# A change to a kernel

A Trainium2 kernel in Tile for eight cores. Each change is traced through the code before it is run; then its result is given, and at the end why.

## The inputs

From the reference program:

~~~python
kernel_name = 'mk_xattn_ffn_d1_seqx_r4_e6dd6f'
~~~

The reference program's inputs, by name, type and shape, before any split over the cores:

~~~text
x: bfloat16 [32, 128, 512]
ctx_2048: bfloat16 [32, 128, 512]
mask_Bx1xSxS_fk0: bfloat16 [32, 1, 128, 128]
L0_xattn_Wq: bfloat16 [512, 512]
L0_xattn_Wk: bfloat16 [512, 512]
L0_xattn_Wv: bfloat16 [512, 512]
L0_xattn_Wo: bfloat16 [512, 512]
L0_xattn_gate: bfloat16 [1, 32, 1, 1]
L0_ffn_router_w: bfloat16 [8, 512]
L0_ffn_w1: bfloat16 [8, 704, 512]
L0_ffn_w2: bfloat16 [8, 512, 352]
~~~

## The kernel

This version passes the check below.

~~~python
import numpy as np
from contextlib import ExitStack
from concourse import mybir
import concourse.bass as bass
from concourse.replica_groups import get_cc_xor_peer_info
BF = mybir.dt.bfloat16
F32 = mybir.dt.float32
ACT = mybir.ActivationFunctionType
ALU = mybir.AluOpType
AX = mybir.AxisListType
ENG = mybir.EngineType
GROUP = [list(range(8))]
ALLC = ("core_a", "core_b", "hbm")
MT = [(0, 128), (128, 128), (256, 96)]
def input_shard_spec():
    return {
        "x": (ALLC, None, None),
        "ctx_2048": (ALLC, None, None),
        "mask_Bx1xSxS_fk0": (ALLC, None, None, None),
        "L0_ffn_w1": (ALLC, None, None),
        "L0_ffn_w2": (ALLC, None, None),
    }
def _consts():
    inv = 1.0 / 10000.0 ** (np.arange(0, 16, 2, dtype=np.float32) / 16)
    f = np.outer(np.arange(128, dtype=np.float32), inv).astype(np.float32)
    c, s = np.cos(f), np.sin(f)
    cos = np.concatenate([c, c], -1)
    sin = np.concatenate([-s, s], -1)
    rope = np.stack([cos * 0.25, sin * 0.25, cos, sin], 1).astype(np.float32)
    ident = np.eye(128, dtype=np.float32)
    sel = np.zeros((8, 8, 128), np.float32)
    for e in range(8):
        sel[e, e] = 1.0
    return rope, ident, sel
def kernel(tc, ins, outs):
    nc = tc.nc
    x, ctx, mask = ins["x"], ins["ctx_2048"], ins["mask_Bx1xSxS_fk0"]
    out = outs[0]
    rope_np, ident_np, sel_np = _consts()
    rope_d = nc.inline_tensor(rope_np.reshape(128, 64), "rope_c")
    ident_d = nc.inline_tensor(ident_np, "ident_c")
    sel_d = nc.inline_tensor(sel_np.reshape(8, 1024), "sel_c")
    with ExitStack() as es:
        P1 = es.enter_context(tc.sbuf_pool(name="const", bufs=1))
        W3 = es.enter_context(tc.sbuf_pool(name="work3", bufs=4))
        ea = ExitStack()
        PA = ea.enter_context(tc.sbuf_pool(name="attn", bufs=1))
        WK = ea.enter_context(tc.sbuf_pool(name="work", bufs=2))
        WB = ea.enter_context(tc.sbuf_pool(name="workb", bufs=1))
        PSU = es.enter_context(tc.psum_pool(name="psu", bufs=6))
        PSO = es.enter_context(tc.psum_pool(name="pso", bufs=2))
        def sc():
            return PSU.tile([128, 512], F32, name="sc", tag="u")
        def pm():
            return PSU.tile([128, 512], F32, name="pm", tag="u")
        def pmb():
            return PSU.tile([128, 1024], BF, name="pmb", tag="u")
        epsb = P1.tile([128, 1], F32, name="epsb")
        nc.vector.memset(epsb[:], 1e-5)
        xs = PA.tile([128, 4, 512], BF, name="xs")
        cs = PA.tile([128, 4, 512], BF, name="cs")
        wq = PA.tile([128, 4, 512], BF, name="wq")
        wk = PA.tile([128, 4, 512], BF, name="wk")
        wv = PA.tile([128, 4, 512], BF, name="wv")
        wo = PA.tile([128, 4, 512], BF, name="wo")
        ident = P1.tile([128, 128], BF, name="ident")
        gt = PA.tile([128, 32], BF, name="gt")
        rope = PA.tile([128, 4, 16], F32, name="rope")
        ms = PA.tile([128, 4, 128], BF, name="ms")
        w1 = PA.tile([128, 6, 512], BF, name="w1")
        w2 = PA.tile([128, 4, 352], BF, name="w2")
        w1d, w2d = ins["L0_ffn_w1"], ins["L0_ffn_w2"]
        wr = lambda n: ins[n].rearrange("(k p) n -> p k n", p=128)
        nc.sync.dma_start(xs[:, 0, :], x[0, :, :])
        nc.gpsimd.dma_start(ident[:], ident_d[:])
        nc.scalar.dma_start(wq[:], wr("L0_xattn_Wq"))
        nc.sync.dma_start(cs[:, 0, :], ctx[0, :, :])
        nc.sync.dma_start(wk[:], wr("L0_xattn_Wk"))
        nc.sync.dma_start(rope[:].rearrange("p a b -> p (a b)"), rope_d[:])
        nc.scalar.dma_start(wv[:], wr("L0_xattn_Wv"))
        nc.sync.dma_start(gt[:], ins["L0_xattn_gate"].rearrange("o h a b -> o (h a b)").broadcast_to([128, 32]))
        nc.sync.dma_start(ms[:], mask.rearrange("b o q k -> q (b o) k"))
        for b in range(1, 4):
            nc.sync.dma_start(xs[:, b, :], x[b, :, :])
            nc.sync.dma_start(cs[:, b, :], ctx[b, :, :])
        for g in range(2):
            for m, (o, n) in enumerate(MT):
                nc.sync.dma_start(w1[:n, g * 3 + m, :], w1d[0, g * 352 + o : g * 352 + o + n, :])
        nc.scalar.dma_start(w2[:], w2d.rearrange("o (a p) i -> p (o a) i", p=128))
        nc.scalar.dma_start(wo[:], wr("L0_xattn_Wo"))
        sel = P1.tile([8, 8, 128], BF, name="sel")
        nc.gpsimd.dma_start(sel[:].rearrange("p a b -> p (a b)"), sel_d[:])
        rw = PA.tile([8, 512], BF, name="rw")
        nc.sync.dma_start(rw[:], ins["L0_ffn_router_w"][:, :])
        gts = PA.tile([128, 32], F32, name="gts")
        nc.scalar.activation(gts[:], gt[:], ACT.Tanh)
        nc.scalar.preload_act_table_set("natural_log_exp_and_others")
        NB = 2
        QA, KA, AKA, VA, AVA = [], [], [], [], []
        for i in range(NB):
            q = PA.tile([128, 32, 32], BF, name=f"qa{i}")
            nc.vector.memset(q[:], 0.0)
            nc.vector.memset(q[:, :, 16:17], 1.0)
            k = PA.tile([128, 32, 32], BF, name=f"ka{i}")
            nc.vector.memset(k[:], 0.0)
            ak = PA.tile([128, 32, 32], BF, name=f"aka{i}")
            nc.vector.memset(ak[:], 0.0)
            nc.vector.memset(ak[:, :, 17:19], 1.0)
            v = PA.tile([128, 32, 17], BF, name=f"va{i}")
            nc.gpsimd.memset(v[:], 1.0)
            av = PA.tile([128, 32, 17], BF, name=f"ava{i}")
            nc.gpsimd.memset(av[:], 1.0)
            QA.append(q); KA.append(k); AKA.append(ak); VA.append(v); AVA.append(av)
        x2 = P1.tile([128, 4, 512], F32, name="x2")
        h2T = P1.tile([128, 4, 512], BF, name="h2T")
        cwT = P1.tile([8, 512], BF, name="cwT")
        negM = PA.tile([128, 4], F32, name="negM")
        mk = PA.tile([128, 4], BF, name="mk")
        rcs = PA.tile([128, 4, 4, 2, 8], F32, name="rcs")
        def rstd(mv, n):
            rs = WK.tile([128, n], F32, name=f"rs{n}")
            nc.scalar.activation(rs[:], mv[:, :, 1], ACT.Ln, bias=epsb[:])
            nc.scalar.activation(rs[:], rs[:], ACT.Exp, scale=-0.5)
            return rs
        def stats(mv, i, src):
            st = WK.tile([128, 6], F32, name="st")
            nc.vector.bn_stats(st[:], src)
            nc.vector.bn_aggr(mv[:, i, :], st[:])
        def norm(dst, src, mv, rs, i):
            nc.vector.tensor_scalar(dst, src, mv[:, i, 0:1], rs[:, i : i + 1], ALU.subtract, ALU.mult)
        def transpose4(dst, src, eng):
            pt = pmb()
            for k in range(4):
                nc.tensor.transpose(pt[:, k * 128 : k * 128 + 128], src[:, k * 128 : k * 128 + 128], ident[:])
            v = pt[:, :512].rearrange("p (k t) -> p k t", k=4)
            if eng == "act":
                nc.scalar.copy(dst, v)
            else:
                nc.vector.tensor_copy(dst, v)
        def proj(xT, w):
            p = pm()
            for k in range(4):
                nc.tensor.matmul(p[:], xT[:, k, :], w[:, k, :], start=(k == 0), stop=(k == 3))
            return p
        def transposeG(dst, src, g0, g1):
            pt = pmb()
            for g in range(g0, g1):
                nc.tensor.transpose(pt[:, (g - g0) * 128 : (g - g0) * 128 + 128], src[:, g * 4 : g * 4 + 4, :].rearrange("p a b -> p (a b)"), ident[:])
            nc.vector.tensor_copy(dst, pt[:, : (g1 - g0) * 128].rearrange("p (g t) -> p g t", t=128))
        def rope_mul(p, c, s):
            qs = WK.tile([128, 32, 16], BF, name="qs")
            nc.scalar.copy(qs[:].rearrange("p h d -> p (h d)"), p[:])
            t1 = WK.tile([128, 32, 16], BF, name="t1")
            t2 = WK.tile([128, 32, 16], BF, name="t2")
            for hf in range(2):
                nc.gpsimd.tensor_tensor(
                    t2[:, :, hf * 8 : hf * 8 + 8], qs[:, :, (1 - hf) * 8 : (1 - hf) * 8 + 8],
                    rope[:, s : s + 1, hf * 8 : hf * 8 + 8].broadcast_to([128, 32, 8]), ALU.mult)
            nc.gpsimd.tensor_tensor(t1[:], qs[:], rope[:, c : c + 1, :].broadcast_to([128, 32, 16]), ALU.mult)
            return t1, t2
        def masks():
            pt = pmb()
            for b in range(4):
                nc.tensor.transpose(pt[:, b * 128 : b * 128 + 128], ms[:, b, :], ident[:])
            nc.vector.tensor_reduce(mk[:], pt[:, :512].rearrange("p (b q) -> p b q", b=4), AX.X, ALU.max)
            nc.vector.tensor_reduce(negM[:], ms[:], AX.X, ALU.max)
            nc.vector.tensor_scalar(negM[:], negM[:], -1.0, None, ALU.mult)
        state = {}
        hs = PA.tile([128, 4, 512], BF, name="hs")
        def ln1(b0, b1):
            n = b1 - b0
            mv = WK.tile([128, n, 2], F32, name=f"mv{n}")
            for i in range(n):
                stats(mv, i, xs[:, b0 + i, :])
            rs = rstd(mv, n)
            for i in range(n):
                norm(hs[:, b0 + i, :], xs[:, b0 + i, :], mv, rs, i)
        def front(b):
            i = b % NB
            Q, K, AK = QA[i], KA[i], AKA[i]
            hT = WK.tile([128, 4, 128], BF, name="hT")
            cT = WK.tile([128, 4, 128], BF, name="cT")
            KT = WK.tile([128, 2, 8, 128], BF, name="KT")
            QT = WK.tile([128, 8, 128], BF, name="QT")
            QT2 = WK.tile([128, 8, 128], BF, name="QT2")
            m = WK.tile([128, 8, 4], F32, name="m")
            hi = WK.tile([128, 32], BF, name="hi")
            state[b] = (KT, QT, QT2)
            transpose4(hT[:], hs[:, b, :], "act")
            yield
            p = proj(hT, wq)
            tq = rope_mul(p, 0, 1)
            yield
            transpose4(cT[:], cs[:, b, :], "dve")
            yield
            p = proj(hT, wk)
            tk = rope_mul(p, 2, 3)
            yield
            p = proj(cT, wk)
            nc.scalar.copy(AK[:, :, 0:16], p[:].rearrange("p (h d) -> p h d", d=16))
            yield
            nc.vector.tensor_tensor(Q[:, :, 0:16], tq[0][:], tq[1][:], ALU.add)
            p = proj(hT, wv)
            nc.scalar.copy(VA[i][:, :, 0:16], p[:].rearrange("p (h d) -> p h d", d=16))
            yield
            transposeG(KT[:, 1, :, :], AK, 0, 8)
            yield
            transposeG(QT[:], Q, 0, 8)
            yield
            def smax(g4, j2):
                ts = [sc(), sc()]
                for a in range(4):
                    for dj in range(2):
                        j = j2 + dj
                        nc.tensor.matmul(ts[dj][:, a * 128 : a * 128 + 128], QT[32 * j : 32 * j + 16, g4 + a, :],
                                         KT[32 * j : 32 * j + 16, 1, g4 + a, :], start=True, stop=True, skip_group_check=True)
                for dj in range(2):
                    nc.vector.tensor_reduce(m[:, g4 : g4 + 4, j2 + dj], ts[dj][:].rearrange("p (a k) -> p a k", a=4), AX.X, ALU.max)
            def mslots(h0):
                mm = m[:].rearrange("p g j -> p (g j)")[:, h0 : h0 + 16]
                hh = hi[:, h0 : h0 + 16]
                nc.vector.tensor_scalar(hh, mm, -1.0, None, ALU.mult)
                nc.vector.tensor_copy(Q[:, h0 : h0 + 16, 17], hh)
                nc.vector.scalar_tensor_tensor(Q[:, h0 : h0 + 16, 18], mm, -1.0, hh, ALU.mult, ALU.subtract)
            smax(0, 0)
            yield
            p = proj(cT, wv)
            nc.scalar.copy(AVA[i][:, :, 0:16], p[:].rearrange("p (h d) -> p h d", d=16))
            yield
            smax(0, 2)
            mslots(0)
            yield
            nc.vector.tensor_tensor(K[:, :, 0:16], tk[0][:], tk[1][:], ALU.add)
            nc.vector.tensor_copy(K[:, :, 16:17], mk[:, b : b + 1].unsqueeze(2).broadcast_to([128, 32, 1]))
            transposeG(KT[:, 0, :, :], K, 0, 8)
            yield
            smax(4, 0)
            yield
            transposeG(QT2[:, 0:4, :], Q, 0, 4)
            yield
            smax(4, 2)
            mslots(16)
            yield
            transposeG(QT2[:, 4:8, :], Q, 4, 8)
            yield
        atts = {}
        def back(b):
            i = b % NB
            KT, QT, QT2 = state[b]
            att = WK.tile([128, 512], BF, name="att")
            atts[b] = att
            def scores(u, s):
                ts = [sc(), sc()]
                kc = (17, 19)[s]
                qq = (QT, QT2)[s]
                g4, j2 = (u // 2) * 4, (u % 2) * 2
                for a in range(4):
                    for k in range(2):
                        j = j2 + k
                        g = g4 + a
                        c = a * 128
                        nc.tensor.matmul(ts[k][:, c : c + 128], KT[32 * j : 32 * j + kc, s, g, :],
                                         qq[32 * j : 32 * j + kc, g, :], start=True, stop=True, skip_group_check=True)
                ps = []
                for k in range(2):
                    pT = W3.tile([128, 4, 128], BF, name="pT")
                    nc.scalar.activation(pT[:].rearrange("p a k -> p (a k)"), ts[k][:], ACT.Exp,
                                         bias=(negM[:, b : b + 1] if s == 0 else 0.0))
                    ps.append(pT)
                return ps
            def av(O, u, s, ps):
                vv = (VA, AVA)[s][i]
                g4, j2 = (u // 2) * 4, (u % 2) * 2
                for k in range(2):
                    for a in range(4):
                        nc.tensor.matmul(O[:, s, a * 2 + k, :], ps[k][:, a, :], vv[:, (g4 + a) * 4 + j2 + k, :],
                                         start=True, stop=True, skip_group_check=True)
            def finish(O, u):
                g4, j2 = (u // 2) * 4, (u % 2) * 2
                rc = rcs[:, b, u, :, :]
                nc.vector.reciprocal(rc, O[:, :, :, 16])
                rv = rc[:, 1, :].rearrange("p (a k) -> p a k", k=2)
                nc.vector.tensor_tensor(rv, rv, gts[:].rearrange("p (g j) -> p g j", j=4)[:, g4 : g4 + 4, j2 : j2 + 2], ALU.mult)
                o1 = WK.tile([128, 2, 8, 16], F32, name="o1")
                nc.vector.tensor_tensor(o1[:], O[:, :, :, 0:16], rc.unsqueeze(3).broadcast_to([128, 2, 8, 16]), ALU.mult)
                ov_ = att[:].rearrange("p (g j d) -> p g j d", j=4, d=16)[:, g4 : g4 + 4, j2 : j2 + 2, :]
                of = o1[:].rearrange("p s (a k) d -> p s a k d", k=2)
                nc.gpsimd.tensor_tensor(ov_, of[:, 0], of[:, 1], ALU.add)
            prev = None
            O = None
            for u in range(4):
                for s in range(2):
                    ps = scores(u, s)
                    yield
                    if prev is not None:
                        av(*prev)
                        if prev[2] == 1:
                            finish(prev[0], prev[1])
                    if s == 0:
                        Ot = PSO.tile([128, 512], F32, name="O")
                        O = Ot[:, :272].rearrange("p (s h d) -> p s h d", s=2, d=17)
                    prev = (O, u, s, ps)
            yield
            av(*prev)
            finish(prev[0], prev[1])
        def tail(b):
            att = atts[b]
            aT = WK.tile([128, 4, 128], BF, name="aT")
            transpose4(aT[:], att, "act")
            yield
            p = proj(aT, wo)
            nc.vector.tensor_tensor(x2[:, b, :], p[:], xs[:, b, :], ALU.add)
            mv = WK.tile([128, 1, 2], F32, name="mv1")
            stats(mv, 0, x2[:, b, :])
            rs = rstd(mv, 1)
            yield
            h2 = WK.tile([128, 512], BF, name="h2")
            norm(h2[:], x2[:, b, :], mv, rs, 0)
            yield
            tsl = slice(b * 128, b * 128 + 128)
            transpose4(h2T[:, :, tsl], h2, "act")
            yield
            p = pm()
            for k in range(4):
                nc.tensor.matmul(p[:, :8], h2T[:, k, tsl], rT[:, k, :], start=(k == 0), stop=(k == 3))
            lg = WK.tile([128, 8], F32, name="lg")
            nc.vector.tensor_copy(lg[:], p[:, :8])
            tp = WK.tile([128, 8], F32, name="tp")
            nc.vector.max(tp[:], lg[:])
            nm = WK.tile([128, 1], F32, name="nm")
            nc.vector.tensor_scalar(nm[:], tp[:, 0:1], -1.0, None, ALU.mult)
            ex = WK.tile([128, 8], F32, name="ex")
            nc.scalar.activation(ex[:], lg[:], ACT.Exp, bias=nm[:])
            yield
            nc.vector.scalar_tensor_tensor(ex[:], lg[:], tp[:, 1:2], ex[:], ALU.is_ge, ALU.mult)
            sm = WK.tile([128, 1], F32, name="sm")
            nc.vector.tensor_reduce(sm[:], ex[:], AX.X, ALU.add)
            nc.vector.reciprocal(sm[:], sm[:])
            cw = WK.tile([128, 8], BF, name="cw")
            nc.vector.tensor_scalar(cw[:], ex[:], sm[:], None, ALU.mult)
            yield
            pt = pmb()
            nc.tensor.transpose(pt[:8, :128], cw[:], ident[:])
            nc.vector.tensor_copy(cwT[:, tsl], pt[:8, :128])
            yield
        def run(*gens):
            gens = [[g, n, 0] for g, n in gens]
            while gens:
                g = min(gens, key=lambda t: (t[2] + 0.5) / t[1])
                try:
                    next(g[0])
                    g[2] += 1
                except StopIteration:
                    gens.remove(g)
        mine = PA.tile([128, 4352], BF, name="mine")
        every = P1.tile([128, 8, 4352], BF, name="every")
        rT = PA.tile([128, 4, 8], BF, name="rT")
        def weights():
            w1t = mine[:, 0:2816].rearrange("p (k c) -> p k c", k=4)
            w2t = mine[:, 2816:4352].rearrange("p (m c) -> p m c", m=3)
            nc.vector.memset(w2t[96:128, 2, :], 0.0)
            for k in range(4):
                pt = pmb()
                c = 0
                for g in range(2):
                    for m, (o, n) in enumerate(MT):
                        nc.tensor.transpose(pt[:, c : c + n], w1[:n, g * 3 + m, k * 128 : k * 128 + 128], ident[:n, :n])
                        c += n
                nc.vector.tensor_copy(w1t[:, k, :], pt[:, :704])
            for m, (o, n) in enumerate(MT):
                pt = pmb()
                for a in range(4):
                    nc.tensor.transpose(pt[:n, a * 128 : a * 128 + 128], w2[:, a, o : o + n], ident[:])
                nc.vector.tensor_copy(w2t[:n, m, :], pt[:n, :512])
            with tc.collective(replica_groups=GROUP, shared_outs=[every[:]], sems=1) as cc:
                (recv,) = cc.sems
                cc.remote_dma_broadcast_einops(every[:], mine[:], remote_sem=recv, repeat="R p f -> S p R f")
                cc.wait_inc(recv, 16, acquire=[every[:]])
            pt = pmb()
            for k in range(4):
                nc.tensor.transpose(pt[:, k * 8 : k * 8 + 8], rw[:, k * 128 : k * 128 + 128], ident[:8, :8])
            nc.vector.tensor_copy(rT[:].rearrange("p k e -> p (k e)"), pt[:, :32])
        NF, NBK, NT = 16, 9, 6
        ln1(0, 1)
        masks()
        run((front(0), NF))
        weights()
        ln1(1, 4)
        run((front(1), NF), (back(0), NBK))
        run((front(2), NF), (back(1), NBK), (tail(0), NT))
        run((front(3), NF), (back(2), NBK), (tail(1), NT))
        run((back(3), NBK), (tail(2), NT))
        run((tail(3), NT))
        ea.close()
        PA = es.enter_context(tc.sbuf_pool(name="moe", bufs=1))
        WK = es.enter_context(tc.sbuf_pool(name="work2", bufs=2))
        acts = PA.tile([128, 24, 512], BF, name="acts")
        for e in range(8):
            ew1 = every[:, e, 0:2816].rearrange("p (k c) -> p k c", k=4)
            p = pm()
            nc.tensor.matmul(p[:], sel[:, e, :], cwT[:], start=True, stop=True)
            cb = WK.tile([128, 512], BF, name="cb")
            nc.scalar.copy(cb[:], p[:])
            for m, (o, n) in enumerate(MT):
                pg, pu = sc(), sc()
                for k in range(4):
                    nc.tensor.matmul(pg[:n, :], ew1[:, k, o : o + n], h2T[:, k, :], start=(k == 0), stop=(k == 3))
                for k in range(4):
                    nc.tensor.matmul(pu[:n, :], ew1[:, k, 352 + o : 352 + o + n], h2T[:, k, :], start=(k == 0), stop=(k == 3))
                sg = W3.tile([128, 512], BF, name="sg")
                nc.scalar.activation(sg[:n, :], pg[:n, :], ACT.Silu)
                tu = W3.tile([128, 512], BF, name="tu")
                nc.vector.tensor_tensor(tu[:n, :], sg[:n, :], pu[:n, :], ALU.mult)
                nc.vector.tensor_tensor(acts[:n, e * 3 + m, :], tu[:n, :], cb[:n, :], ALU.mult)
        ov = PA.tile([128, 4, 512], BF, name="ov")
        full = PA.tile([128, 4, 8, 512], BF, name="full")
        outv = out.rearrange("(r t) p n -> t p r n", r=8)
        with tc.collective(replica_groups=GROUP, shared_outs=[full[:]], sems=4) as cc:
            for t in range(4):
                p = pm()
                for e in range(8):
                    ew2 = every[:, e, 2816:4352].rearrange("p (m c) -> p m c", m=3)
                    for m, (o, n) in enumerate(MT):
                        nc.tensor.matmul(p[:], acts[:n, e * 3 + m, t * 128 : t * 128 + 128], ew2[:n, m, :],
                                         start=(e == 0 and m == 0), stop=(e == 7 and m == 2))
                nc.vector.tensor_tensor(ov[:, t, :], p[:], x2[:, t, :], ALU.add)
                send_chunk(tc, cc, t, full, ov, outv)
def send_chunk(tc, cc, t, full, ov, outv):
    nc = tc.nc
    for arm in tc.SwitchCoreId([ENG.Pool, ENG.SP], n=128):
        r = arm.logical % 8
        if r == 0:
            if t == 0:
                cc.wait_entry_barrier(synchronizes=[full[:]])
            total = 0
            for p in range(1, 8):
                pi = get_cc_xor_peer_info(arm.logical + p, p, node_id_4=arm.node_id_4)
                total += bin(pi.peer_dma_mask).count("1")
            cc.wait_inc(cc.sems[t], total, acquire=[full[:]])
            nc.sync.dma_start(outv[t, :, 0, :], ov[:, t, :])
            nc.sync.dma_start(outv[t, :, 1:8, :], full[:, t, 1:8, :])
        else:
            pi = get_cc_xor_peer_info(arm.logical, r, node_id_4=arm.node_id_4)
            cc.remote_dma(full[:, t, r, :], ov[:, t, :], remote_sem=cc.sems[t], pid=pi.peer_pid,
                          routing_id=pi.peer_routing_id, dma_engine_mask=pi.peer_dma_mask)
~~~

## The check

Each version is built for the chip and then run in the instruction-level simulator with its race detector on. The run must end, and the outputs must be finite and agree with the reference within bounds. A version can fail by a data race, a semaphore race, a deadlock, NaN or inf, wrong values, a read of memory that it has not written, or a refusal by the build. The simulator fills memory that was never written with NaN and refuses most reads of bytes that still belong to an earlier tile. Tile gives a tile its slot at its first write; tiles of one tag take their slots in the order in which the code first writes them, while other ready work may be reordered; a deadlock over slots is found when the kernel is built.

## Change 1, to the kernel above

~~~diff
--- before.py
+++ after.py
@@ -1,4 +1,5 @@
 import numpy as np
+import ml_dtypes
 from contextlib import ExitStack
 from concourse import mybir
 import concourse.bass as bass
@@ -30,8 +31,9 @@
     ident = np.eye(128, dtype=np.float32)
     sel = np.zeros((8, 8, 128), np.float32)
     for e in range(8):
-        sel[e, e] = 1.0
-    return rope, ident, sel
+        sel[e, e] = 0.5
+    bf = ml_dtypes.bfloat16
+    return rope, ident.astype(bf), sel.astype(bf)
 def kernel(tc, ins, outs):
     nc = tc.nc
     x, ctx, mask = ins["x"], ins["ctx_2048"], ins["mask_Bx1xSxS_fk0"]
@@ -42,11 +44,12 @@
     sel_d = nc.inline_tensor(sel_np.reshape(8, 1024), "sel_c")
     with ExitStack() as es:
         P1 = es.enter_context(tc.sbuf_pool(name="const", bufs=1))
-        W3 = es.enter_context(tc.sbuf_pool(name="work3", bufs=4))
+        W3 = es.enter_context(tc.sbuf_pool(name="work3", bufs=3))
         ea = ExitStack()
         PA = ea.enter_context(tc.sbuf_pool(name="attn", bufs=1))
         WK = ea.enter_context(tc.sbuf_pool(name="work", bufs=2))
-        WB = ea.enter_context(tc.sbuf_pool(name="workb", bufs=1))
+        WT = ea.enter_context(tc.sbuf_pool(name="workt", bufs=3))
+        ew = ExitStack()
         PSU = es.enter_context(tc.psum_pool(name="psu", bufs=6))
         PSO = es.enter_context(tc.psum_pool(name="pso", bufs=2))
         def sc():
@@ -55,8 +58,6 @@
             return PSU.tile([128, 512], F32, name="pm", tag="u")
         def pmb():
             return PSU.tile([128, 1024], BF, name="pmb", tag="u")
-        epsb = P1.tile([128, 1], F32, name="epsb")
-        nc.vector.memset(epsb[:], 1e-5)
         xs = PA.tile([128, 4, 512], BF, name="xs")
         cs = PA.tile([128, 4, 512], BF, name="cs")
         wq = PA.tile([128, 4, 512], BF, name="wq")
@@ -67,50 +68,55 @@
         gt = PA.tile([128, 32], BF, name="gt")
         rope = PA.tile([128, 4, 16], F32, name="rope")
         ms = PA.tile([128, 4, 128], BF, name="ms")
-        w1 = PA.tile([128, 6, 512], BF, name="w1")
-        w2 = PA.tile([128, 4, 352], BF, name="w2")
+        PW = ew.enter_context(tc.sbuf_pool(name="wts", bufs=1))
+        w1 = PW.tile([128, 6, 512], BF, name="w1")
+        w2 = PW.tile([128, 4, 352], BF, name="w2")
         w1d, w2d = ins["L0_ffn_w1"], ins["L0_ffn_w2"]
         wr = lambda n: ins[n].rearrange("(k p) n -> p k n", p=128)
-        nc.sync.dma_start(xs[:, 0, :], x[0, :, :])
-        nc.gpsimd.dma_start(ident[:], ident_d[:])
-        nc.scalar.dma_start(wq[:], wr("L0_xattn_Wq"))
-        nc.sync.dma_start(cs[:, 0, :], ctx[0, :, :])
-        nc.sync.dma_start(wk[:], wr("L0_xattn_Wk"))
-        nc.sync.dma_start(rope[:].rearrange("p a b -> p (a b)"), rope_d[:])
-        nc.scalar.dma_start(wv[:], wr("L0_xattn_Wv"))
-        nc.sync.dma_start(gt[:], ins["L0_xattn_gate"].rearrange("o h a b -> o (h a b)").broadcast_to([128, 32]))
-        nc.sync.dma_start(ms[:], mask.rearrange("b o q k -> q (b o) k"))
-        for b in range(1, 4):
-            nc.sync.dma_start(xs[:, b, :], x[b, :, :])
-            nc.sync.dma_start(cs[:, b, :], ctx[b, :, :])
+        sel = P1.tile([8, 8, 128], BF, name="sel")
+        rw = PW.tile([8, 512], BF, name="rw")
+        gts = PA.tile([128, 32], F32, name="gts")
+        nc.scalar.preload_act_table_set("exp_and_others")
+        ld = nc.sync.dma_start
+        ld(xs[:, 0, :], x[0, :, :])
+        ld(ident[:], ident_d[:])
+        ld(wq[:], wr("L0_xattn_Wq"))
+        ld(cs[:, 0, :], ctx[0, :, :])
+        ld(wk[:], wr("L0_xattn_Wk"))
+        ld(rope[:].rearrange("p a b -> p (a b)"), rope_d[:])
+        ld(ms[:], mask.rearrange("b o q k -> q (b o) k"))
         for g in range(2):
             for m, (o, n) in enumerate(MT):
-                nc.sync.dma_start(w1[:n, g * 3 + m, :], w1d[0, g * 352 + o : g * 352 + o + n, :])
-        nc.scalar.dma_start(w2[:], w2d.rearrange("o (a p) i -> p (o a) i", p=128))
-        nc.scalar.dma_start(wo[:], wr("L0_xattn_Wo"))
-        sel = P1.tile([8, 8, 128], BF, name="sel")
-        nc.gpsimd.dma_start(sel[:].rearrange("p a b -> p (a b)"), sel_d[:])
-        rw = PA.tile([8, 512], BF, name="rw")
-        nc.sync.dma_start(rw[:], ins["L0_ffn_router_w"][:, :])
-        gts = PA.tile([128, 32], F32, name="gts")
-        nc.scalar.activation(gts[:], gt[:], ACT.Tanh)
-        nc.scalar.preload_act_table_set("natural_log_exp_and_others")
-        NB = 2
+                ld(w1[:n, g * 3 + m, :], w1d[0, g * 352 + o : g * 352 + o + n, :])
+        ld(xs[:, 1, :], x[1, :, :])
+        ld(wv[:], wr("L0_xattn_Wv"))
+        ld(cs[:, 1, :], ctx[1, :, :])
+        ld(w2[:], w2d.rearrange("o (a p) i -> p (o a) i", p=128))
+        ld(gt[:], ins["L0_xattn_gate"].rearrange("o h a b -> o (h a b)").broadcast_to([128, 32]))
+        ld(rw[:], ins["L0_ffn_router_w"][:, :])
+        ld(wo[:], wr("L0_xattn_Wo"))
+        for b in range(2, 4):
+            ld(xs[:, b, :], x[b, :, :])
+            ld(cs[:, b, :], ctx[b, :, :])
+        ld(sel[:].rearrange("p a b -> p (a b)"), sel_d[:])
+        NB = 3
         QA, KA, AKA, VA, AVA = [], [], [], [], []
         for i in range(NB):
-            q = PA.tile([128, 32, 32], BF, name=f"qa{i}")
-            nc.vector.memset(q[:], 0.0)
-            nc.vector.memset(q[:, :, 16:17], 1.0)
-            k = PA.tile([128, 32, 32], BF, name=f"ka{i}")
-            nc.vector.memset(k[:], 0.0)
-            ak = PA.tile([128, 32, 32], BF, name=f"aka{i}")
-            nc.vector.memset(ak[:], 0.0)
-            nc.vector.memset(ak[:, :, 17:19], 1.0)
+            if i < 2:
+                q = PA.tile([128, 32, 32], BF, name=f"qa{i}")
+                nc.gpsimd.memset(q[:], 0.0)
+                nc.gpsimd.memset(q[:, :, 16:17], 1.0)
+                k = PA.tile([128, 32, 32], BF, name=f"ka{i}")
+                nc.gpsimd.memset(k[:], 0.0)
+                ak = PA.tile([128, 32, 32], BF, name=f"aka{i}")
+                nc.gpsimd.memset(ak[:], 0.0)
+                nc.gpsimd.memset(ak[:, :, 17:19], 1.0)
+                QA.append(q); KA.append(k); AKA.append(ak)
             v = PA.tile([128, 32, 17], BF, name=f"va{i}")
             nc.gpsimd.memset(v[:], 1.0)
             av = PA.tile([128, 32, 17], BF, name=f"ava{i}")
             nc.gpsimd.memset(av[:], 1.0)
-            QA.append(q); KA.append(k); AKA.append(ak); VA.append(v); AVA.append(av)
+            VA.append(v); AVA.append(av)
         x2 = P1.tile([128, 4, 512], F32, name="x2")
         h2T = P1.tile([128, 4, 512], BF, name="h2T")
         cwT = P1.tile([8, 512], BF, name="cwT")
@@ -118,10 +124,22 @@
         mk = PA.tile([128, 4], BF, name="mk")
         rcs = PA.tile([128, 4, 4, 2, 8], F32, name="rcs")
         def rstd(mv, n):
-            rs = WK.tile([128, n], F32, name=f"rs{n}")
-            nc.scalar.activation(rs[:], mv[:, :, 1], ACT.Ln, bias=epsb[:])
-            nc.scalar.activation(rs[:], rs[:], ACT.Exp, scale=-0.5)
-            return rs
+            v = WK.tile([128, n], F32, name=f"rv{n}")
+            y = WK.tile([128, n], F32, name=f"ry{n}")
+            t = WK.tile([128, n], F32, name=f"rt{n}")
+            I32 = mybir.dt.int32
+            nc.vector.tensor_scalar(v[:], mv[:, :, 1], 1e-5, None, ALU.add)
+            nc.vector.tensor_scalar(t[:].bitcast(I32), v[:].bitcast(I32), 1, None, ALU.logical_shift_right)
+            nc.vector.tensor_scalar(y[:].bitcast(I32), t[:].bitcast(I32), -1, 0x5F3759DF, ALU.mult, ALU.add)
+            nc.vector.tensor_scalar(v[:], v[:], -0.5, None, ALU.mult)
+            for _ in range(3):
+                if n == 1:
+                    nc.vector.scalar_tensor_tensor(t[:], y[:], y[:], v[:], ALU.mult, ALU.mult)
+                else:
+                    nc.vector.tensor_tensor(t[:], y[:], y[:], ALU.mult)
+                    nc.vector.tensor_tensor(t[:], t[:], v[:], ALU.mult)
+                nc.vector.scalar_tensor_tensor(y[:], t[:], 1.5, y[:], ALU.add, ALU.mult)
+            return y
         def stats(mv, i, src):
             st = WK.tile([128, 6], F32, name="st")
             nc.vector.bn_stats(st[:], src)
@@ -177,12 +195,12 @@
                 norm(hs[:, b0 + i, :], xs[:, b0 + i, :], mv, rs, i)
         def front(b):
             i = b % NB
-            Q, K, AK = QA[i], KA[i], AKA[i]
+            Q, K, AK = QA[b % 2], KA[b % 2], AKA[b % 2]
             hT = WK.tile([128, 4, 128], BF, name="hT")
             cT = WK.tile([128, 4, 128], BF, name="cT")
-            KT = WK.tile([128, 2, 8, 128], BF, name="KT")
+            KT = WT.tile([128, 2, 8, 128], BF, name="KT")
             QT = WK.tile([128, 8, 128], BF, name="QT")
-            QT2 = WK.tile([128, 8, 128], BF, name="QT2")
+            QT2 = WT.tile([128, 8, 128], BF, name="QT2")
             m = WK.tile([128, 8, 4], F32, name="m")
             hi = WK.tile([128, 32], BF, name="hi")
             state[b] = (KT, QT, QT2)
@@ -252,7 +270,7 @@
             def scores(u, s):
                 ts = [sc(), sc()]
                 kc = (17, 19)[s]
-                qq = (QT, QT2)[s]
+                qq = QT2
                 g4, j2 = (u // 2) * 4, (u % 2) * 2
                 for a in range(4):
                     for k in range(2):
@@ -263,7 +281,7 @@
                                          qq[32 * j : 32 * j + kc, g, :], start=True, stop=True, skip_group_check=True)
                 ps = []
                 for k in range(2):
-                    pT = W3.tile([128, 4, 128], BF, name="pT")
+                    pT = W3.tile([128, 4, 128], BF, name="pT", bufs=4)
                     nc.scalar.activation(pT[:].rearrange("p a k -> p (a k)"), ts[k][:], ACT.Exp,
                                          bias=(negM[:, b : b + 1] if s == 0 else 0.0))
                     ps.append(pT)
@@ -343,22 +361,22 @@
             nc.tensor.transpose(pt[:8, :128], cw[:], ident[:])
             nc.vector.tensor_copy(cwT[:, tsl], pt[:8, :128])
             yield
-        def run(*gens):
-            gens = [[g, n, 0] for g, n in gens]
-            while gens:
-                g = min(gens, key=lambda t: (t[2] + 0.5) / t[1])
-                try:
-                    next(g[0])
-                    g[2] += 1
-                except StopIteration:
-                    gens.remove(g)
-        mine = PA.tile([128, 4352], BF, name="mine")
+        def run(*streams):
+            ev = []
+            for si, (g, n, t0, d) in enumerate(streams):
+                ev += [(t0 + d * (k + 0.5) / n, si) for k in range(n)]
+            for _, si in sorted(ev):
+                next(streams[si][0], None)
+            for st in streams:
+                for _ in st[0]:
+                    pass
+        mine = PW.tile([128, 4352], BF, name="mine")
         every = P1.tile([128, 8, 4352], BF, name="every")
         rT = PA.tile([128, 4, 8], BF, name="rT")
         def weights():
             w1t = mine[:, 0:2816].rearrange("p (k c) -> p k c", k=4)
             w2t = mine[:, 2816:4352].rearrange("p (m c) -> p m c", m=3)
-            nc.vector.memset(w2t[96:128, 2, :], 0.0)
+            nc.gpsimd.memset(w2t[96:128, 2, :], 0.0)
             for k in range(4):
                 pt = pmb()
                 c = 0
@@ -367,11 +385,13 @@
                         nc.tensor.transpose(pt[:, c : c + n], w1[:n, g * 3 + m, k * 128 : k * 128 + 128], ident[:n, :n])
                         c += n
                 nc.vector.tensor_copy(w1t[:, k, :], pt[:, :704])
+                yield
             for m, (o, n) in enumerate(MT):
                 pt = pmb()
                 for a in range(4):
                     nc.tensor.transpose(pt[:n, a * 128 : a * 128 + 128], w2[:, a, o : o + n], ident[:])
                 nc.vector.tensor_copy(w2t[:n, m, :], pt[:n, :512])
+                yield
             with tc.collective(replica_groups=GROUP, shared_outs=[every[:]], sems=1) as cc:
                 (recv,) = cc.sems
                 cc.remote_dma_broadcast_einops(every[:], mine[:], remote_sem=recv, repeat="R p f -> S p R f")
@@ -380,66 +400,82 @@
             for k in range(4):
                 nc.tensor.transpose(pt[:, k * 8 : k * 8 + 8], rw[:, k * 128 : k * 128 + 128], ident[:8, :8])
             nc.vector.tensor_copy(rT[:].rearrange("p k e -> p (k e)"), pt[:, :32])
-        NF, NBK, NT = 16, 9, 6
-        ln1(0, 1)
-        masks()
-        run((front(0), NF))
-        weights()
-        ln1(1, 4)
-        run((front(1), NF), (back(0), NBK))
-        run((front(2), NF), (back(1), NBK), (tail(0), NT))
-        run((front(3), NF), (back(2), NBK), (tail(1), NT))
-        run((back(3), NBK), (tail(2), NT))
-        run((tail(3), NT))
-        ea.close()
-        PA = es.enter_context(tc.sbuf_pool(name="moe", bufs=1))
-        WK = es.enter_context(tc.sbuf_pool(name="work2", bufs=2))
-        acts = PA.tile([128, 24, 512], BF, name="acts")
-        for e in range(8):
-            ew1 = every[:, e, 0:2816].rearrange("p (k c) -> p k c", k=4)
-            p = pm()
-            nc.tensor.matmul(p[:], sel[:, e, :], cwT[:], start=True, stop=True)
-            cb = WK.tile([128, 512], BF, name="cb")
-            nc.scalar.copy(cb[:], p[:])
-            for m, (o, n) in enumerate(MT):
-                pg, pu = sc(), sc()
-                for k in range(4):
-                    nc.tensor.matmul(pg[:n, :], ew1[:, k, o : o + n], h2T[:, k, :], start=(k == 0), stop=(k == 3))
-                for k in range(4):
-                    nc.tensor.matmul(pu[:n, :], ew1[:, k, 352 + o : 352 + o + n], h2T[:, k, :], start=(k == 0), stop=(k == 3))
-                sg = W3.tile([128, 512], BF, name="sg")
-                nc.scalar.activation(sg[:n, :], pg[:n, :], ACT.Silu)
-                tu = W3.tile([128, 512], BF, name="tu")
-                nc.vector.tensor_tensor(tu[:n, :], sg[:n, :], pu[:n, :], ALU.mult)
-                nc.vector.tensor_tensor(acts[:n, e * 3 + m, :], tu[:n, :], cb[:n, :], ALU.mult)
-        ov = PA.tile([128, 4, 512], BF, name="ov")
-        full = PA.tile([128, 4, 8, 512], BF, name="full")
-        outv = out.rearrange("(r t) p n -> t p r n", r=8)
-        with tc.collective(replica_groups=GROUP, shared_outs=[full[:]], sems=4) as cc:
-            for t in range(4):
+            yield
+        def misc():
+            masks()
+            yield
+            ln1(1, 4)
+            yield
+            nc.scalar.activation(gts[:], gt[:], ACT.Tanh)
+            yield
+        ov = xs
+        def moe1(h, acts):
+            tsl = slice(h * 256, h * 256 + 256)
+            for e in range(8):
+                ew1 = every[:, e, 0:2816].rearrange("p (k c) -> p k c", k=4)
                 p = pm()
+                nc.tensor.matmul(p[:, :256], sel[:, e, :], cwT[:, tsl], start=True, stop=True)
+                cb = W3.tile([128, 256], BF, name="cb")
+                nc.scalar.copy(cb[:], p[:, :256])
+                for m, (o, n) in enumerate(MT):
+                    pg = pm()
+                    for q in range(2):
+                        for k in range(4):
+                            nc.tensor.matmul(pg[:n, q * 256 : q * 256 + 256], ew1[:, k, q * 352 + o : q * 352 + o + n], h2T[:, k, tsl],
+                                             start=(k == 0), stop=(k == 3), skip_group_check=True)
+                    th = W3.tile([128, 256], BF, name="th")
+                    nc.scalar.activation(th[:n, :], pg[:n, 0:256], ACT.Tanh, scale=0.5)
+                    tg = W3.tile([128, 256], BF, name="tg")
+                    nc.vector.scalar_tensor_tensor(tg[:n, :], th[:n, :], 1.0, pg[:n, 0:256], ALU.add, ALU.mult)
+                    tu = W3.tile([128, 256], BF, name="tu")
+                    nc.vector.tensor_tensor(tu[:n, :], tg[:n, :], pg[:n, 256:512], ALU.mult)
+                    nc.gpsimd.tensor_tensor(acts[:n, e * 3 + m, :], tu[:n, :], cb[:n, :], ALU.mult)
+                    yield
+        def moe2(h, acts, cc, ov, full):
+            for t in range(2 * h, 2 * h + 2):
+                p = PSO.tile([128, 512], F32, name="O")
                 for e in range(8):
                     ew2 = every[:, e, 2816:4352].rearrange("p (m c) -> p m c", m=3)
                     for m, (o, n) in enumerate(MT):
-                        nc.tensor.matmul(p[:], acts[:n, e * 3 + m, t * 128 : t * 128 + 128], ew2[:n, m, :],
+                        c = (t % 2) * 128
+                        nc.tensor.matmul(p[:], acts[:n, e * 3 + m, c : c + 128], ew2[:n, m, :],
                                          start=(e == 0 and m == 0), stop=(e == 7 and m == 2))
                 nc.vector.tensor_tensor(ov[:, t, :], p[:], x2[:, t, :], ALU.add)
-                send_chunk(tc, cc, t, full, ov, outv)
-def send_chunk(tc, cc, t, full, ov, outv):
+                send_chunk(tc, cc, t, full, ov)
+                yield
+        ln1(0, 1)
+        run((misc(), 3, 0.05, 0.6), (front(0), 16, 0, 0.8), (weights(), 8, 0.2, 0.6), (front(1), 16, 0.35, 0.8))
+        ew.close()
+        PM = ea.enter_context(tc.sbuf_pool(name="acts", bufs=1))
+        acts = [PM.tile([128, 24, 256], BF, name=f"acts{h}") for h in range(2)]
+        run((back(0), 10, 1, 0.9), (front(2), 16, 1, 1), (back(1), 10, 1.9, 1), (tail(0), 7, 2, 0.6), (front(3), 16, 2, 1),
+            (back(2), 10, 3, 1), (tail(1), 7, 2.95, 0.5), (moe1(0, acts[0]), 24, 3.5, 1.7),
+            (back(3), 10, 4, 1), (tail(2), 7, 4.05, 0.6), (tail(3), 7, 5.05, 0.6))
+        full = nc.dram_tensor("full_d", [4, 8, 128, 512], BF)[:, :, :, :]
+        outv = out.rearrange("(r t) p n -> t r p n", r=8)
+        with tc.collective(replica_groups=GROUP, shared_outs=[full], sems=4) as cc:
+            run((moe1(1, acts[1]), 24, 0, 1), (moe2(0, acts[0], cc, ov, full), 2, 0.05, 0.1))
+            run((moe2(1, acts[1], cc, ov, full), 2, 0, 1))
+            receive(tc, cc, full, ov, outv)
+        ea.close()
+def send_chunk(tc, cc, t, full, ov):
+    for arm in tc.SwitchCoreId([ENG.Pool], n=128):
+        r = arm.logical % 8
+        if r != 0:
+            pi = get_cc_xor_peer_info(arm.logical, r, node_id_4=arm.node_id_4)
+            cc.remote_dma(full[t, r, :, :], ov[:, t, :], remote_sem=cc.sems[t], pid=pi.peer_pid,
+                          routing_id=pi.peer_routing_id, dma_engine_mask=pi.peer_dma_mask)
+def receive(tc, cc, full, ov, outv):
     nc = tc.nc
     for arm in tc.SwitchCoreId([ENG.Pool, ENG.SP], n=128):
         r = arm.logical % 8
         if r == 0:
-            if t == 0:
-                cc.wait_entry_barrier(synchronizes=[full[:]])
+            cc.wait_entry_barrier(synchronizes=[full])
             total = 0
             for p in range(1, 8):
                 pi = get_cc_xor_peer_info(arm.logical + p, p, node_id_4=arm.node_id_4)
                 total += bin(pi.peer_dma_mask).count("1")
-            cc.wait_inc(cc.sems[t], total, acquire=[full[:]])
-            nc.sync.dma_start(outv[t, :, 0, :], ov[:, t, :])
-            nc.sync.dma_start(outv[t, :, 1:8, :], full[:, t, 1:8, :])
-        else:
-            pi = get_cc_xor_peer_info(arm.logical, r, node_id_4=arm.node_id_4)
-            cc.remote_dma(full[:, t, r, :], ov[:, t, :], remote_sem=cc.sems[t], pid=pi.peer_pid,
-                          routing_id=pi.peer_routing_id, dma_engine_mask=pi.peer_dma_mask)
+            for t in range(4):
+                cc.wait_inc(cc.sems[t], total, acquire=[full])
+                nc.sync.dma_start(outv[t, 0, :, :], ov[:, t, :])
+                nc.sync.dma_start(outv[t, 1:8, :, :], full[t, 1:8, :, :])
~~~

### Trace

1. The hunks, in the diff's order:
   - `_consts`: `ident` and `sel` become bf16, and the ones in `sel` become 0.5.
   - Pools: `work3` bufs go 4 to 3, `workb` goes, `workt` (3) and stack `ew` come, `epsb` goes.
   - Loads: `w1`, `w2`, `rw`, `mine` move to pool `wts`, and every load goes on `nc.sync`.
   - Setup: table set `exp_and_others`, `NB = 3` for V and AV only, memsets on gpsimd.
   - `rstd`: integer seed and Newton steps on VectorE.
   - `front`/`back`: `KT` and `QT2` in `WT`, scores read `QT2` only, `pT` has `bufs=4`.
   - `run`: a fixed timetable; `weights` and `misc` are generators.
   - MoE: two token halves, Silu through Tanh, `ov = xs`.
   - Tail: `full` in DRAM, `send_chunk` and `receive` split.

2. Constants. `ld(ident[:], ident_d[:])` and the `sel` load are now bf16 to bf16. The Trainium skill's DMA page makes a casting DMA SWDGE only, so moving these to sync is legal only without a cast, which holds. `rope` is F32 on both sides. `sel` gives `cb = 0.5*cw`, and `tg = (tanh(g/2)+1)*g` equals `2*silu(g)`. The product is the old one.

3. `rstd`. `t = bits >> 1`, then `y = -t + 0x5F3759DF` on int32. The ALU is fp32, so the integer add is inexact above 2^24. Does that spoil the seed? Values near 2^30 round by tens of units out of a 2^23 mantissa, about 1e-5 relative, far under the seed's own 3%. Then `v = -0.5v`, `t = y*y*v`, `y = (t+1.5)*y`, three times, which converges to fp32. For n = 1 the scalar `y[:]` is [128,1], legal; n = 3 takes two `tensor_tensor`. `epsb` has no reader left.

4. Tables. ACT now uses Exp, Tanh and copy; Ln and Silu are gone. Tanh sits with exp in `exp_and_others`.

5. Scores with `QT2`. For s = 0, `kc = 17` reads rows 0 to 16: q and the 1 at column 16. `QT2` is transposed after `mslots`, which writes columns 17 and 18 only, so rows 0 to 16 equal those of `QT`. For s = 1 it is as before.

6. Timetable, first run. Front(0) step k is at 0.025+0.05k, front(1) at 0.375+0.05k. Does front(1) read `hs[:,1,:]` before it is written? `misc` step 1 (`ln1(1,4)`) is at 0.05+0.6*1.5/3 = 0.35, earlier. `masks` at 0.15 precedes the `mk` read at front(0) step 11 (0.575). `weights` has 4+3+1 yields; Tanh into `gts` is at 0.55. Every stream is drained before `ew.close()`.

7. Slots of `t1`/`t2` (2 each). First writes: f0.tq, f0.tk, f1.tq, f1.tk. f1.tk is written at 0.525, while its slot comes free at front(0)'s K add at 0.575. Does that close a cycle? The K add needs f0.tk, `K` and then `mk`, none behind f1.tk. In f1's step the PSUM tile is emptied by the copy into `qs`, whose slot is freed by f0.tk's finished products, so tag `u` is not held. The K add can be scheduled while the gpsimd product waits. No cycle.

8. Second run. back(0) steps fall in 1.045 to 1.855, back(1) 1.95 to 2.85, back(2) 3.05 to 3.95, back(3) 4.05 to 4.95: never two backs, so `O` (2) and `pT` (two old plus two new) suffice. back has 9 yields, and its tenth step finishes it. tail(0) starts at 2.04, tail(1) 2.99, tail(2) 4.09, tail(3) 5.09, each after its back. `att` for b = 2 is first written after tail(0) reads. front(3) first writes `KT` near 2.41 and VA[0] near 2.34, after back(0) at 1.855. tail(1) ends at 2.95+0.5*6.5/7 = 3.414; moe1(0) starts at 3.535 and needs columns 0 to 255 of `cwT` and `h2T`, written by then.

9. MoE PSUM. In `pg` the q = 0 group finishes its four matmuls, then q = 1 starts in the same bank on columns 256 to 511. The second `start` clears bits, not data, and no later matmul adds to q = 0. `tg` and `tu` each read one PSUM tensor, within the VectorE limit. The gpsimd product reads SBUF only. moe2 accumulates all 24 matmuls in one step into a bank of `O`.

10. Space after `acts` opens, per partition, tiles padded to 32 bytes:
    - P1: 256+2048+8192+4096+1024+69632 = 85248.
    - PA: six 4096 loads 24576; gt 64, rope 256, ms 1024, gts 128; qa/ka/aka 12288; va/ava 6528; negM and mk 64; rcs 1024; hs 4096; rT 64. Sum 50112.
    - WK: small statistics 288, qs/t1/t2 3072, hT/cT 2048, QT 2048, m/hi 192, att/o1/aT/h2 4096, router tiles 192; 11936 times 2 = 23872.
    - WT 18432; W3 4096+6144 = 10240; acts 24576.
    
    The total is 212480. The Trainium skill's SBUF page gives about 208 KiB usable, 212992. It fits by 512 bytes. In the first run `wts` is 18688 instead of 24576, so lower. PSUM stays 6+2 banks.

11. `ew.close()` is last-opened-first among the SBUF pools. `acts` then covers `w1`, `w2`, `rw`, `mine`. Could `acts` overwrite `mine` during the broadcast? The slot's release depends on every accessor of `mine`, the broadcast included.

12. `ov = xs`. `ov[:, t, :]` is written in moe2, after tail(t) read `xs[:, t, :]`, a tracked WAR. Both are BF of one shape.

13. Output. Senders write `full[t, r]` on core 0 and raise `cc.sems[t]`. The receiver waits for `total` on sem t, then reads `full[t, 1:8]`; each t has its own semaphore and region. `wait_entry_barrier` moved to the receiver's late arm. Senders printed no explicit barrier in either version, and how `remote_dma` meets the entry barrier is not printed. `full` is a fresh DRAM tensor that no earlier instruction touches, so an early arrival destroys nothing. `outv` is "t r p n", matching `full[t, 1:8]` as [7,128,512]; slot 0 comes from `ov`. No cycle: all sends precede the waits, and senders wait on nothing from the receiver's drain.

14. Weighing. No fault was met. The riskiest new access is the remote write into DRAM `full`, closed by `cc.wait_inc(cc.sems[t], total, acquire=[full])` ahead of the read; the few hundred spare bytes of SBUF come next, as a build risk. The forecast is a pass.

Verdict before the run: it passes the check (chance of passing: 77 in 100).

### Result

The version passed the check.

## Why change 1 passed

A near version deadlocked:

~~~text
concourse.bass_interp.DeadlockException: Deadlock detected!
Tile O_1441 (needed by I-1462, InstMatmult from kernel.py::294) is waiting for a slot of tag 'O' (without tag= or offset=, a tile's tag is its name) of pool 'pso' (bufs=2); all of that tag's slots are held by O_1332, O_927.
Tile pT_1480 (needed by I-1481, InstActivation from kernel.py::285) is waiting for a slot of tag 'pT' (without tag= or offset=, a tile's tag is its name) of pool 'work3' (bufs=4); all of that tag's slots are held by pT_1412, pT_1414, pT_1452, pT_1454.
[cut]
~~~

From that version to this one:

~~~diff
--- before.py
+++ after.py
@@ -449,7 +449,7 @@
         PM = ea.enter_context(tc.sbuf_pool(name="acts", bufs=1))
         acts = [PM.tile([128, 24, 256], BF, name=f"acts{h}") for h in range(2)]
-        run((back(0), 9, 1, 0.9), (front(2), 16, 1, 1), (back(1), 9, 1.9, 1), (tail(0), 6, 2, 0.6), (front(3), 16, 2, 1),
-            (back(2), 9, 3, 1), (tail(1), 6, 2.95, 0.5), (moe1(0, acts[0]), 24, 3.5, 1.7),
-            (back(3), 9, 4, 1), (tail(2), 6, 4.05, 0.6), (tail(3), 6, 5.05, 0.6))
+        run((back(0), 10, 1, 0.9), (front(2), 16, 1, 1), (back(1), 10, 1.9, 1), (tail(0), 7, 2, 0.6), (front(3), 16, 2, 1),
+            (back(2), 10, 3, 1), (tail(1), 7, 2.95, 0.5), (moe1(0, acts[0]), 24, 3.5, 1.7),
+            (back(3), 10, 4, 1), (tail(2), 7, 4.05, 0.6), (tail(3), 7, 5.05, 0.6))
         full = nc.dram_tensor("full_d", [4, 8, 128, 512], BF)[:, :, :, :]
         outv = out.rearrange("(r t) p n -> t r p n", r=8)
~~~

The place most likely to break was the fixed timetable: `run` calls `next` exactly n times per stream and leaves any remainder to the final drain. `back` has eight yields in its loop and one after it, so the last `av` and `finish` need a tenth `next`. `(back(0), 10, 1, 0.9)` supplies it, at 1.855, before back(1) starts at 1.95.

With 9, each back's last `finish` is written only in the drain, after all scheduled steps. The `O` it reads therefore stays held. The message shows both `O` slots taken by O_1332 and O_927, likely the last tiles of back(1) and back(0), while O_1441, likely back(2)'s first, waits.

The four held `pT` tiles are numbered around O_1441, so they likely belong to the stuck back: its `av` cannot free them without an `O`. Likely the late `finish` cannot run ahead either, because its `o1` comes last in that tag's write order, behind the `o1` tiles of backs still waiting for `O`.

The deciding rule is stated with the check: a tag's tiles are first written in code order. The two-slot limit comes from the code and the message.

`tail` has seven yields. With 6, its `cwT` copy would also fall into the drain, after moe1(0)'s read in code order; no run shows that effect.

On a chip. No chip run of this version is shown, and a pass in the simulator leaves that open.

The trace in hindsight. The forecast was right. Step 8 decided it: "back has 9 yields, and its tenth step finishes it", with no two backs overlapping in the timetable. The step times and the byte total of 212480 recount correctly. The pass settles the fit in SBUF of step 10 for the build and the slot order of step 7. Step 13 left the entry barrier of `remote_dma` to lines not printed, and the pass settles that only for the simulator. Step 8 counted the tail steps through their times without stating its seven yields.

To carry over. When generators are driven by a fixed number of `next` calls, count the yields plus any code after the last one, and check which pool slots stay held if that code slips into a later drain.
